# A change to a kernel

A Trainium2 kernel in raw Bass. Each change is traced through the code before it is run; then its result is given, and at the end why.

## The kernel

This version passes the check below. Parts that the changes do not touch are left out, as marked.

~~~python
from contextlib import ExitStack
import numpy as np
import concourse.bass as bass
from concourse import mybir
F32 = mybir.dt.float32
F32R = mybir.dt.float32r
BF16 = mybir.dt.bfloat16
ALU = mybir.AluOpType
ACT = mybir.ActivationFunctionType
AX_X = mybir.AxisListType.X
P = 128
ROUND = 12582912.0
WHOLE = 8388608.0
LN_EPS = 1e-5
RMS_EPS = 1e-6
A8_EPS = 1e-5
U8_EPS = 1e-8
DVE_STEPS = 21
POOL_STEPS = 7
class Steps:
    def __init__(self, sem, per):
        self.sem, self.per = sem, per
        self.base = self.n = 0
        self.round = None
    def begin(self, b):
        if self.round is None:
            self.base = self.n
        self.n, self.round = 0, b
    def end(self):
        assert self.n == self.per, (self.n, self.per)
    def link(self, eng, ins):
        self.n += 1
        ins.then_inc(self.sem, 1)
        done = self.n if self.round is None else self.round * self.per + (self.base + self.n)
        eng.wait_ge(self.sem, done)
def xattn_ffn_kernel(nc, A, x3_dram, out):
    B, T, D = A["x"].shape
    S = A["ctx"].shape[2]
    INNER = A["wq0"].shape[1]
    F = A["f0w1T"].shape[1]
    H = 16
    DH0 = INNER // H
    DH1 = D // H
    DC = D // P
    IC = INNER // P
    FC = F // P
    KT = 3
# ... lines 48 to 54 stand in the diff
    CW = CH * T
    assert NCH * CH == B and CW <= 512
    assert B * D <= IC * SE + KT * INNER + 3 * KT * D and NCH * DC * CW <= 4 * DC * INNER
    G = H
    PAIRS = H // 2
    HEADS1 = [8 * c + n for c in range(DC) for n in (0, 4, 2, 6, 1, 5, 3, 7)]
    with ExitStack() as ctx:
        def sb(name, shape, dt=F32):
            return ctx.enter_context(nc.sbuf_tensor(name, shape, dt))
        def sem(name):
            return ctx.enter_context(nc.semaphore(name))
        ps = ctx.enter_context(nc.psum_tensor("ps", [P, 4, 512], F32))
        pt = ctx.enter_context(nc.psum_tensor("pt", [P, 2, 512], F32))
        pa = ctx.enter_context(nc.psum_tensor("pa", [P, 2, 512], F32))
        pt_b0, pt_b1 = (pt[:, n, :].bitcast(BF16) for n in range(2))
        pa_b0 = pa[:, 0, :].bitcast(BF16)
        ident = sb("ident", [P, P])
        identb = sb("identb", [P, P], BF16)
        ones = sb("ones", [P, P])
        mask1 = sb("mask1", [P, 4])
        nhalf = sb("nhalf", [P, KT * H])
        lneps = sb("lneps", [P, 1])
        whole = sb("whole", [P, 2])
        bo = sb("bo", [T, D])
        ropq = sb("ropq", [T, 2, DH1])
        ropk = sb("ropk", [SK, KT, 2, DH1])
        nwq = sb("nwq", [T, 2, DH1])
        nwk = sb("nwk", [SK, 2, DH1])
        with nc.sbuf_tensor("last_weights", [P, 2, DC * INNER], F32) as wqo0:
            pass
        wq0 = sb("wq0", [P, DC, INNER])
        wo0_hi = sb("wo0_hi", [P, IC, D], F32R)
        with nc.sbuf_tensor("w3", [P, 2, DC * F], F32) as w3_room:
            pass
        w3 = [w3_room[:, n, :] for n in range(2)]
        wk0 = [sb(f"wk0_{n}", [P, DC, INNER], F32R) for n in ("hi", "lo")]
        wv0 = [sb(f"wv0_{n}", [P, DC, INNER], F32R) for n in ("hi", "lo")]
        wkv1 = [sb(f"wkv1_{n}", [P, DC, 2 * D], F32R) for n in ("hi", "lo")]
        wq1 = sb("wq1_sb", [P, DC, D])
        wo1 = sb("wo1_sb", [P, DC, D])
        f0w1 = sb("f0w1_q", [P, DC, F], BF16)
        f0w2 = sb("f0w2_q", [P, FC, D], BF16)
        convw = sb("convw", [P, FC, 3])
        convb = sb("convb", [P, FC])
        wmean = sb("wmean", [P, 8])
        with nc.sbuf_tensor("f1w_room", [P, DC * F], F32) as f1w_room:
            pass
        prob_last = sb("prob_last", [P, 4 * SE])
        q0_lo = sb("q0_lo", [P, SPLIT, T], F32R)
        sb("f1w_rest", [P, DC * F - 4 * SE - SPLIT * T])
        f1w1 = f1w_room[:, 0:DC * F // 2].bitcast(BF16).rearrange("p (c f) -> p c f", c=DC)
        f1w2 = f1w_room[:, DC * F // 2:DC * F].bitcast(BF16).rearrange("p (f d) -> p f d", f=FC)
        f1b1 = sb("f1b1", [P, FC])
        f1b2 = sb("f1b2", [P, DC])
        with nc.sbuf_tensor("stage", [P, 2, 2048], F32) as stage_room:
            pass
        stage = [stage_room[:, n, :] for n in range(2)]
        oT_lo = sb("oT_lo", [P, IC, T], F32R)
        k0_split = [sb("k0_split", [P, 2, SE], F32R)]
        q0_hi = sb("q0_hi", [P, SPLIT, T], F32R)
        sb("spare", [P, 2048 - IC * T - 2 * SE - SPLIT * T])
        wo0_lo = sb("wo0_lo", [P, IC, D], F32R)
        xin = sb("xin", [T, D])
        xbo = sb("xbo", [T, D])
        craw = sb("craw", [P, DC, S])
        cT = [sb(f"cT_{n}", [P, DC, SE], F32R) for n in ("hi", "lo")]
        k0_size, v0_size, k1_size = IC * SE, KT * INNER, KT * D
        room = sb("room", [P, k0_size + v0_size + 3 * k1_size])
        kT0 = room[:, 0:k0_size].rearrange("p (c s) -> p c s", c=IC)
        v0 = room[:, k0_size:k0_size + v0_size].rearrange("p (k n) -> p k n", k=KT)
        k1, k1a, k1b = (room[0:SK, k0_size + v0_size + n * k1_size:k0_size + v0_size + (n + 1) * k1_size]
                        .rearrange("p (k d) -> p k d", k=KT) for n in range(3))
        x3_all = room[0:T, 0:B * D].rearrange("p (b d) -> p b d", b=B)
        EARLY = min((k0_size + v0_size) // D, B - CH - 1)
        with nc.sbuf_tensor("q_room", [P, 2 * IC * T], F32) as q_room:
            pass
        q0 = sb("q0", [P, IC, T])
        q1 = sb("q1", [P, 4, T])
        q1_hi = sb("q1_hi", [P, 4, T], F32R)
        xn0T = sb("xn0T", [P, DC, T])
        xn2T = sb("xn2T", [P, DC, T])
        prob_first = sb("prob", [T, 4, S])
        prob_rings = [prob_first[:, :, :], prob_last[0:T, 0:4 * S].rearrange("p (h s) -> p h s", h=4)]
        def prob(p, n):
            return prob_rings[p % 4 // 2][:, 2 * (p % 2) + n, :]
        probT = sb("probT", [SK, 8, KT, T])
        def flat(t, dt=F32):
            names = "abcde"[: len(t.shape) - 1]
            v = t[:] if len(names) == 1 else t[:].rearrange(f"p {' '.join(names)} -> p ({' '.join(names)})")
            return v.bitcast(dt)
        with nc.sbuf_tensor("hq3_room", [P, IC * T], F32) as hq3_room:
            pass
        oT = sb("oT", [P, IC, T], F32R)
        oT1 = sb("oT1", [P, DC, T])
        x1 = sb("x1", [T, D])
        x2 = sb("x2", [T, D])
        x3 = sb("x3", [T, D])
        xn = sb("xn", [T, D])
        xn0 = sb("xn0", [T, D])
        xr = sb("xr", [T, D])
        xq = sb("xq", [T, D], BF16)
        xqT = sb("xqT", [P, DC, T], BF16)
        st = sb("st", [T, 4, 8])
        am = sb("am", [T, 8])
        diag = sb("diag", [T, T])
        rb = sb("rb", [P, T])
        with nc.sbuf_tensor("hp", [P, FC, T + 2], F32) as hp, nc.sbuf_tensor("z", [P, FC, T], F32) as z, \
                nc.sbuf_tensor("th", [P, FC, T], F32) as th:
# ... lines 163 to 169 stand in the diff
        krs = sb("krs", [SK, 3, KT * H])
        qsq = hr[:, 0:D]
        q1b = sb("q1b", [T, D])
        qrs = sb("qrs", [T, 3, H])
        kT1 = sb("kT1", [P, DC, SE])
        v1 = sb("v1", [SK, KT, H // 2, 4, DH1])
        nmx = sb("nmx", [T, 2 * H])
        rsum = sb("rsum", [T, 2 * H])
        rinv = sb("rinv", [T, 2 * H])
        mr = sb("mr", [T, B, 2])
        mx3 = sb("mx3", [T, B])
        t8 = sb("t8", [P, 16, FC])
        wnat = [flat(wqo0, BF16)[:, n * DC * F:(n + 1) * DC * F] for n in range(2)]
        xqT3 = flat(wqo0, BF16)[:, 0:NCH * DC * CW].rearrange("p (c d n) -> p c d n", c=NCH, d=DC)
        scaled = flat(prob_first)[:, 0:CH * D].rearrange("p (c d) -> p c d", c=CH)
        outc = flat(probT)[0:T, 0:CH * D].rearrange("p (c d) -> p c d", c=CH)
        row_scale = flat(z)[0:T, 0:2 * B].rearrange("p (n b) -> p n b", n=2)
        x3n = hr[:, :].rearrange("p (c d) -> p c d", c=CH)
        xq3 = hq[:, :].rearrange("p (c d) -> p c d", c=CH)
        hrel = [stage[n % 2][:, n // 2 * 2 * CW:(n // 2 + 1) * 2 * CW].rearrange("p (c n) -> p c n", c=2)
                for n in range(4)]
        hq3 = [flat(room, BF16)[:, n:n + HT * CW].rearrange("p (f n) -> p f n", f=HT)
               for room, n in ((q_room, 0), (q_room, HT * CW), (hp, 0), (hq3_room, 0))]
        hidden_a = [ps[:, 0:2, 0:CW], ps[:, 2:4, 0:CW], pt[:, 0:2, 0:CW]]
        hidden_b = hidden_a[0:2]
        mxh = flat(th)[:, 0:NCH * FC].rearrange("p (c f) -> p c f", f=FC)
        row2 = flat(th)[0:T, NCH * FC:NCH * FC + 2 * D].rearrange("p (n d) -> p n d", n=2)
        dg2 = flat(z)[:, 2 * B:2 * B + 2 * D].rearrange("p (n d) -> p n d", n=2)
        stage_half, hi_half, lo_half = ([v[:, :, n * INNER // 2:(n + 1) * INNER // 2] for n in range(2)]
                                        for v in (stage[0].rearrange("p (c n) -> p c n", c=DC), wk0[0], wk0[1]))
        names = (
            "const_in wk0_in wk0b_in wv0_in wkv1_in f0w1_in f0w2_in late_in w_hi w_lo ident_ready zeros_ready "
            "wsum_ready wsum_done w_scale w_round w_clip w_quant wo0_in wo0_hi wo0_lo f1w1_in f1w2_in "
            "x_in ctx_in cT_hi cT_lo k0_ready k0_sb v0_ready v0_sb var0 rstd0 xn0_ready xT0_ready xT0_sb "
            "q0_ready q0_sb k0_hi k0_lo k1_hi k1_lo hp_zero xbo_ready scores maxed exped recip normed pT pT_even pT_odd pv o_sb o1_sb o_lo wo_ready x1_ready "
            "var1 rstd1 xq_ready diag_ready xqT_ready rb_ready xqT_sb rb_sb kv1_ready kv1_sb h_ready h_sb conv0 "
            "conv_ready tanh_ready y_ready yT_ready am_ready hr_ready hq_ready hqT_ready hqT_sb ffn_ready x2_ready "
            "var2 rstd2 xn2_ready xn2T_ready xn2T_sb q1_ready q1_sq q1_var q1_rstd q1_read q1_rope q1_norm q1T_ready q1_sb q1_sb_act "
            "k1_sq k1_var k1_rope k1T_ready k1T_sb wo1_ready x3_ready x3_out dve_steps pool_steps "
            "dve_end wT_ready wT_sb rstd3 g_ready g_used x3_in x3_last scales3 xn3_ready xq3_ready xq3T_ready xq3T_sb hA_ready "
            "hA_max row_ready row_sb hB_ready hB_relu hB_q o3_ready o3_scaled x3b_ready o3_sum o3_low o3_high"
        ).split()
        s = {n: sem(n) for n in names}
        block = ctx.enter_context(nc.Block())
        AHEAD = 2
        ROWS = ((0, 64), (64, T))
        LEAD = 4
        def v0_bank(i):
            return (ps[0:SK, 1, :], ps[0:SK, 2, :], ps[0:SK, 3, :], ps[0:SK, 3, :], pt[0:SK, 1, :], pa[0:SK, 0, :])[i]
        OPENING, MIDDLE, CLOSING = range(3)
        def pair_of(i, part):
            if part == OPENING:
                return 0, i
            if part == CLOSING:
                return 1, i
            if i < LEAD:
                return 0, i
            return (1, i - LEAD) if i < LEAD + PAIRS else (0, i - PAIRS)
        def by_rows(i, part):
            return i % 2 == 1 and i + 1 + AHEAD < (G if part == MIDDLE else PAIRS)
        def third_room(i, part):
            first = LEAD + 2 if part == MIDDLE else 0
            return part != OPENING and by_rows(i, part) and first < i < first + PAIRS - 2
        pt_upper = pt[0:SK, 0, 0:2 * KT * 64]
        def pt_lower(i, part):
            return (pa[0:SK, 0, :] if third_room(i, part) else pt[0:SK, 1, :])[:, 0:2 * KT * (T - 64)]
        def whole_bank(i, n, part):
            return 1 - n if third_room(i - 1, part) else n
        def at(i, part, b):
            return i if part == OPENING else b * G + (PAIRS + i)
        @block.sync
        def _(sp):
            def load_w(dst, src, name):
                sp.dma_start(dst, src).then_inc(s[name], 16)
            def load_ctx(k):
                sp.dma_start(craw[:], A["ctx"][k].rearrange("(c p) s -> p c s", p=P)).then_inc(s["ctx_in"], 16)
            def load_x(k):
                sp.dma_start(xin[:], A["x"][k]).then_inc(s["x_in"], 16)
            wk0_half = [A["wk0"].rearrange("(c p) n -> p c n", p=P)[:, :, n * INNER // 2:(n + 1) * INNER // 2] for n in range(2)]
            load_w(stage_half[0], wk0_half[0], "wk0_in")
# ... lines 250 to 308 left out
        def _(pe):
# ... lines 310 to 321 left out
            def k0_terms(j, first=0, end=len(TERMS)):
                return exact3(ps[:, (j + 1) % 4, 0:SE], lambda l, c: wk0[l][:, c, j * P:(j + 1) * P],
# ... lines 324 to 350 left out
            def scores(i, part, b):
# ... lines 352 to 354 left out
                j = p - (IC - SPLIT)
                if layer == 0 and part == MIDDLE and j >= 0:
                    pe.wait_ge(s["k0_lo"], b * (SPLIT + 1) + (SPLIT + 1))
                    for q, e in ((q0_hi, 1), (q0_lo, 0), (q0_hi, 0)):
                        for n in range(2):
                            rows = slice(DH0 * n, DH0 * n + DH0)
                            last = pe.matmul(ps[0:T, 2 * (i % 2) + n, 0:SE], q[rows, j, :], k0_split[j][rows, e, :],
# ... lines 362 to 364 left out
                if layer == 1 and p >= HT:
                    for q, e in ((q1_hi, 1), (q1_lo, 0), (q1_hi, 0)):
                        for n in range(2):
                            h = HEADS1[2 * p + n]
                            rows = slice(64 * (h % 8 // 4), 64 * (h % 8 // 4) + 64)
                            last = pe.matmul(ps[0:T, 2 * (i % 2) + n, 0:SE], q[rows, h % 4, :], k1_split[rows, e, :],
# ... lines 371 to 515 left out
            def rest(b, last_batch):
# ... lines 517 to 529 left out
                else:
                    idle_products(14, ps[:, 1, 0:SE])
# ... lines 532 to 551 left out
                else:
                    idle_products(28, ps[:, 1, 0:SE])
# ... lines 554 to 564 left out
                else:
                    idle_products(10, ps[:, 1, 0:SE])
# ... lines 567 to 588 left out
                else:
                    idle_products(8, ps[:, 1, 0:SE])
# ... lines 591 to 607 left out
                else:
                    idle_products(12, ps[:, 1, 0:SE])
# ... lines 610 to 644 left out
            idle_products(12, pt[:, 0, 0:SE])
# ... lines 646 to 667 left out
            idle_products(14, ps[:, 1, 0:SE])
# ... lines 669 to 693 left out
            idle_products(14, pa[:, 1, 0:SE])
# ... lines 695 to 730 left out
        def _(act):
# ... lines 732 to 736 left out
            def k0_copy(k, pieces):
                for j in pieces:
                    act.wait_ge(s["k0_ready"], k * IC + (j + 1))
                    copy(kT0[:, j, :], ps[:, (j + 1) % 4, 0:SE]).then_inc(s["k0_sb"], 1)
# ... lines 741 to 782 left out
                    if part == OPENING and i in (1, 5):
                        weight_shift(i // 5)
                    if part == OPENING and i == 3:
                        weight_round(1)
                    if part == OPENING and i == 6:
                        act.wait_ge(s["wo0_in"], 16)
                        copy(wo0_hi[:], stage[1].rearrange("p (c n) -> p c n", c=IC)).then_inc(s["wo0_hi"], 1)
                    if part == MIDDLE and i == LEAD + PAIRS + 2:
                        o1_copy(part, b)
                    if part == OPENING and i == count - 2:
                        o0_copy(at(HT, part, b))
                    if i >= 1:
                        turned(i - 1, part, b)
                    if i + AHEAD < count:
                        exps(i + AHEAD, part, b)
                        if part == MIDDLE and i == 0:
                            v0_copy(b + 1, [5])
                        if part == MIDDLE and i == 3:
                            query_copies(b)
                        if part == MIDDLE and i == 4:
                            query_upper(b)
                        if part == MIDDLE and i == 5:
                            o0_copy(at(HT, part, b))
                    elif part != CLOSING:
                        kv1_copy(k, i - (count - 2))
                turned(count - 1, part, b)
                if part != CLOSING:
                    kv1_copy(k, 2)
                else:
                    o1_copy(part, b)
            def query_upper(b):
                act.wait_ge(s["q0_sb"], b * 2 + 4)
                copy(q0_hi[:], q0[:, IC - SPLIT:IC, :]).then_inc(s["k0_hi"], 1)
            def key_upper(b, j):
                act.wait_ge(s["k0_sb"], b * IC + 2 * IC)
                copy(k0_split[j][:, 0, :], kT0[:, IC - SPLIT + j, :]).then_inc(s["k0_hi"], 1)
            def key1_upper(b):
                act.wait_ge(s["k1T_sb"], b * DC + DC)
                copy(k1_split[:, 0, :], kT1[:, 1, :]).then_inc(s["k1_hi"], 1)
            def query_copies(b):
                act.wait_ge(s["q1T_ready"], b * DC + DC)
                for m in range(4):
                    ins = act.activation(q1_hi[:, m, :], pa[:, 1, T:2 * T], ACT.Copy, scale=mask1[:, m:m + 1])
                ins.then_inc(s["q1_sb_act"], 1)
            def o0_copy(done):
                act.wait_ge(s["pv"], done)
                copy(oT[:, 0:HT, :], pa[:, 0, 0:HT * T].rearrange("p (j t) -> p j t", j=HT)).then_inc(s["o_sb"], 1)
            def o1_copy(part, b):
                act.wait_ge(s["pv"], at(PAIRS + (LEAD if part == MIDDLE else 0), part, b))
                copy(oT1[:], pa[:, 1, 0:DC * T].rearrange("p (j t) -> p j t", j=DC)).then_inc(s["o1_sb"], 1)
            def rest(b, last_batch):
                if not last_batch:
                    ctx_hi(b + 1)
                act.wait_ge(s["pv"], at(G, MIDDLE, b - 1))
                copy(oT[:, HT:IC, :], pa[:, 1, 0:HT * T].rearrange("p (j t) -> p j t", j=HT)).then_inc(s["o_sb"], 1)
                if not last_batch:
                    k0_copy(b + 1, range(0, 4))
                act.wait_ge(s["xqT_ready"], b + 1)
                copy(xqT[:], pt_b0[:, 0:DC * T].rearrange("p (c t) -> p c t", c=DC)).then_inc(s["xqT_sb"], 1)
                act.wait_ge(s["rb_ready"], b + 1)
                copy(rb[:], pa[:, 1, 0:T]).then_inc(s["rb_sb"], 1)
                if not last_batch:
                    k0_copy(b + 1, [4])
                for j in range(FC):
                    if j % HT == 0:
                        act.wait_ge(s["h_sb"], b * 2 + (j // HT + 1))
                    act.activation(z[:, j, :], hp[:, j, 0:T], ACT.Identity, bias=convb[:, j:j + 1],
                                   scale=convw[:, j, 0:1]).then_inc(s["conv0"], 1)
                if not last_batch:
                    k0_copy(b + 1, [5, 6])
                for n in range(2):
                    act.wait_ge(s["conv_ready"], b * 2 + (n + 1))
                    act.activation(th[:, HT * n:HT * n + HT, :], z[:, HT * n:HT * n + HT, :], ACT.Tanh, scale=0.5)\
                        .then_inc(s["tanh_ready"], 1)
                    if n == 0 and not last_batch:
                        k0_copy(b + 1, [7])
                if not last_batch:
                    v0_copy(b + 1, [0, 1])
                    x0_copy(b + 1)
                act.wait_ge(s["am_ready"], b + 1)
# ... lines 863 to 870 stand in the diff
                        .then_inc(s["hqT_sb"], 1)
                for c in range(DC):
                    act.wait_ge(s["k1T_ready"], b * DC + (c + 1))
# ... lines 874 to 880 stand in the diff
                if not last_batch:
                    exps(0, MIDDLE, b)
                act.wait_ge(s["q1_read"], b + 1)
                act.activation(qsq, pa[0:T, 0, 0:D], ACT.Square, scale=st[:, 2, 2:3]).then_inc(s["q1_sq"], 1)
                if not last_batch:
                    exps(1, MIDDLE, b)
                    v0_copy(b + 1, [4])
                else:
                    query_copies(b)
                    for i in range(AHEAD):
                        exps(i, CLOSING, b)
            def weight_round(n):
                act.wait_ge(s["w_scale"], n + 1)
                act.activation(stage[1 - n], stage[1 - n], ACT.Identity, bias=whole[:, 0:1],
                               scale=wmean[:, (3, 6)[n]:(3, 6)[n] + 1]).then_inc(s["w_round"], 1)
            act.wait_ge(s["wk0_in"], 16)
            copy(hi_half[0], stage_half[0]).then_inc(s["w_hi"], 1)
            act.wait_ge(s["zeros_ready"], 1)
            ctx_hi(0)
            act.wait_ge(s["wk0b_in"], 16)
            copy(hi_half[1], stage_half[1]).then_inc(s["w_hi"], 1)
            act.wait_ge(s["wv0_in"], 16)
            copy(flat(wv0[0], F32R), stage[1]).then_inc(s["w_hi"], 1)
            k0_copy(0, range(4))
            act.wait_ge(s["wkv1_in"], 16)
            copy(flat(wkv1[0], F32R), stage[0][:, 0:DC * 2 * D]).then_inc(s["w_hi"], 1)
            k0_copy(0, range(4, 8))
            v0_copy(0, [0, 1])
            x0_copy(0)
            v0_copy(0, [2, 3])
            weight_round(0)
            v0_copy(0, [4, 5])
            for i in range(AHEAD):
                exps(i, OPENING, 0)
            attention(OPENING, 0)
            with act.Fori(0, B - 1) as b:
                rest(b, False)
                attention(MIDDLE, b)
            rest(B - 1, True)
            attention(CLOSING, B - 1)
            for n, w in enumerate((f1w1, f1w2)):
                for c in range(DC):
                    act.wait_ge(s["wT_ready"], 2 * n + c + 1)
                    src = ps[:, 2 * n + c, :].bitcast(BF16)
                    if n == 0:
                        copy(w[:, c, :], src).then_inc(s["wT_sb"], 1)
                    else:
                        copy(w[:, :, c * P:(c + 1) * P], src.rearrange("p (f d) -> p f d", f=FC))\
                            .then_inc(s["wT_sb"], 1)
            def centre(c):
                for n in range(CH):
                    row = x3_all[:, bass.ds(c * CH + n, 1), :].rearrange("p a d -> p (a d)")
                    act.activation(x3n[:, n, :], row, ACT.Relu,
                                   bias=row_scale[:, 1, bass.ds(c * CH + n, 1)],
                                   scale=row_scale[:, 0, bass.ds(c * CH + n, 1)]).then_inc(s["xn3_ready"], 1)
            def xqT3_copy(c):
                act.wait_ge(s["xq3T_ready"], c + 1)
                copy(xqT3[:, bass.ds(c, 1), :, :].rearrange("p a d n -> p (a d) n"),
                     pa_b0[:, 0:DC * CW].rearrange("p (d n) -> p d n", d=DC)).then_inc(s["xq3T_sb"], 1)
            act.wait_ge(s["x3_in"], 32)
            act.wait_ge(s["scales3"], 1)
            centre(0)
            with act.Fori(0, NCH - 2) as c:
                xqT3_copy(c)
                act.wait_ge(s["xq3_ready"], c + 1)
                centre(c + 1)
            xqT3_copy(NCH - 2)
            act.wait_ge(s["x3_last"], 16)
            act.wait_ge(s["xq3_ready"], NCH - 1)
            centre(NCH - 1)
            xqT3_copy(NCH - 1)
            act.wait_ge(s["scales3"], 2)
            def relu(c, i):
                u = c * 4 + i
                act.wait_ge(s["hB_ready"], u + 1)
                if u >= 4:
                    act.wait_ge(s["hB_q"], u - 1)
                for f in range(2):
                    n = 2 * i + f
                    act.activation(hrel[u % 4][:, f, :], hidden_b[u % 2][:, f, :], ACT.Relu,
# ... lines 961 to 969 left out
        def _(dve):
# ... lines 971 to 1039 left out
            def query_rest(b):
                dve.wait_ge(s["k0_hi"], b * (SPLIT + 1) + (SPLIT + 1))
                dve.wait_ge(s["q0_sb"], b * 2 + 4)
                dve.tensor_tensor(q0_lo[:], q0[:, IC - SPLIT:IC, :], q0_hi[:].bitcast(F32), ALU.subtract)\
                    .then_inc(s["k0_lo"], 1)
            def key_rest(b, j):
                dve.wait_ge(s["k0_hi"], b * (SPLIT + 1) + (j + 1))
                dve.tensor_tensor(k0_split[j][:, 1, :], kT0[:, IC - SPLIT + j, :], k0_split[j][:, 0, :].bitcast(F32),
                                  ALU.subtract).then_inc(s["k0_lo"], 1)
# ... lines 1049 to 1051 left out
                dve.tensor_tensor(oT_lo[:, part, :], pa[:, half, 0:HT * T].rearrange("p (j t) -> p j t", j=HT),
                                  oT[:, part, :].bitcast(F32), ALU.subtract).then_inc(s["o_lo"], 1)
            def k1_squares(b, t):
                dve.wait_ge(s["kv1_sb"], b * KT + (t + 1))
                dve.tensor_reduce(krs[:, 0, t * H:(t + 1) * H], k1a[:, t, :].rearrange("p (h e) -> p h e", e=DH1),
                                  AX_X, ALU.add).then_inc(s["k1_sq"], 1)
            def quantise(dst, src, tmp, b):
                link(dve.tensor_reduce(am[:, 0:1], src, AX_X, ALU.max, apply_absolute_value=True))
                dve.wait_ge(s["rstd1"], b + 1)
                link(dve.tensor_scalar(am[:, 0:1], am[:, 0:1], st[:, 1, 2:3], A8_EPS, ALU.mult, ALU.max))
                link(dve.reciprocal(am[:, 1:2], am[:, 0:1]))
                link(dve.tensor_scalar(am[:, 1:2], am[:, 1:2], st[:, 1, 2:3], 127.0, ALU.mult, ALU.mult))
                link(dve.tensor_scalar(tmp, src, am[:, 1:2], ROUND, ALU.mult, ALU.add))
                return dve.tensor_scalar(dst, tmp, ROUND, 127.0, ALU.subtract, ALU.min)
            def ternary(n, part):
                w, (m, r) = stage[1 - n], ((2, 3), (5, 6))[n]
                if part == 0:
                    dve.wait_ge(s[("f0w1_in", "f0w2_in")[n]], 16)
                    dve.tensor_reduce(wmean[:, n:n + 1], w, AX_X, ALU.add, apply_absolute_value=True)\
                        .then_inc(s["wsum_ready"], 1)
                elif part == 1:
                    dve.wait_ge(s["wsum_done"], n + 1)
                    link(dve.tensor_scalar(wmean[:, m:m + 1], pa[:, 1, n:n + 1], 1.0 / (F * D), 1e-5, ALU.mult,
                                           ALU.max))
                    dve.reciprocal(wmean[:, r:r + 1], wmean[:, m:m + 1]).then_inc(s["w_scale"], 1)
                else:
                    dve.wait_ge(s["w_round"], n + 1)
                    dve.tensor_scalar(w, w, ROUND - 1.0, ROUND + 1.0, ALU.max, ALU.min).then_inc(s["w_clip"], 1)
            def x3_step(n, b):
                if n == 0:
                    dve.wait_ge(s["wo1_ready"], b + 1)
                    dve.wait_ge(s["x3_out"], b * 16 + 16)
                    dve.tensor_tensor(x3[:], ps[0:T, 3, 0:D], x2[:], ALU.add).then_inc(s["x3_ready"], 1)
                elif n == 1:
                    dve.wait_ge(s["x3_ready"], b + 2)
                    dve.tensor_reduce(mx3[:, bass.ds(b, 1)], x3[:], AX_X, ALU.max)
                elif n == 2:
                    link(dve.bn_stats(st[:, 3, 2:8], x3[:]))
                elif n == 3:
                    carry_wait()
                    link(dve.bn_aggr(st[:, 3, 0:2], st[:, 3, 2:8]))
                else:
                    link(dve.tensor_copy(mr[:, bass.ds(b, 1), :].rearrange("p a c -> p (a c)"), st[:, 3, 0:2]))
            def scales(n, part):
                w, rows, width = ((w3[0], FC, D), (w3[1], DC, F))[n]
                by_row = w.rearrange("p (r d) -> p r d", r=rows)
                if part == 0:
                    dve.wait_ge(s["f1w2_in" if n else "f1w1_in"], 16)
                    link(dve.tensor_reduce(t8[:, 8, 0:rows], by_row, AX_X, ALU.max, apply_absolute_value=True))
                    link(dve.tensor_scalar(t8[:, 6 + n, 0:rows], t8[:, 8, 0:rows], U8_EPS, 1.0 / 127.0, ALU.max,
                                           ALU.mult))
                    link(dve.reciprocal(t8[:, 8, 0:rows], t8[:, 6 + n, 0:rows]))
                elif part == 1:
                    link(dve.tensor_tensor(by_row, by_row, t8[:, 8, 0:rows].unsqueeze(2).to_broadcast([P, rows, width]),
                                           ALU.mult))
                else:
                    dve.tensor_scalar(wnat[n], w, ROUND, ROUND, ALU.add, ALU.subtract).then_inc(s["dve_end"], 1)
            def attention(part, b, last_middle=False):
                count = G if part == MIDDLE else PAIRS
                k = 0 if part == OPENING else b + 1
                for i in range(count):
                    if part == OPENING and i == count - 1:
                        dve.wait_ge(s["wo0_hi"], 1)
                        dve.tensor_tensor(wo0_lo[:], stage[1].rearrange("p (c n) -> p c n", c=IC), wo0_hi[:].bitcast(F32),
                                              ALU.subtract).then_inc(s["wo0_lo"], 1)
                    if part == OPENING and i in (1, 2, 4):
                        ternary(1, (1, 2, 4).index(i))
                    if i + AHEAD < count:
                        row_max(i + AHEAD, part, b)
                    if part == MIDDLE and i == 0:
                        query_scale(b, 0)
                    if i + 1 < count:
                        row_sum(i + 1, part, b)
                    if part == MIDDLE and i == 0:
                        query_masks(b)
                    if i >= 1:
                        turned(i - 1, part, b)
                    if part == MIDDLE and i == 1:
                        query_scale(b, 1)
                    if part == CLOSING and i == 0:
# ... lines 1132 to 1138 stand in the diff
                if part == OPENING:
                    dve.wait_ge(s["w_quant"], 2)
                if part != CLOSING:
                    if part == OPENING:
                        values_lo(k, 0)
                    k1_squares(k, 0)
                    if last_middle:
                        scales(0, 0)
                    k1_squares(k, 1)
                turned(count - 1, part, b)
                if last_middle:
                    scales(0, 1)
                if part != CLOSING:
                    k1_squares(k, 2)
                    dve.wait_ge(s["k1_sq"], k * KT + KT)
                    dve.tensor_scalar(krs[:, 1, :], krs[:, 0, :], 1.0 / DH1, RMS_EPS, ALU.mult, ALU.add)\
                        .then_inc(s["k1_var"], 1)
                if part == MIDDLE:
                    for n in range(5):
                        x3_step(n, b)
            def rest(b, last_batch):
                values_lo(b, 1)
                if not last_batch:
                    dve.wait_ge(s["x_in"], b * 16 + 32)
                    moments(xin[:], 0, b + 1)
                else:
                    dve.tensor_scalar(mr[:, 0:B - 1, 1], mr[:, 0:B - 1, 1], LN_EPS, None, ALU.add)\
                        .then_inc(s["dve_end"], 1)
                    scales(0, 2)
                dve.wait_ge(s["wo_ready"], b + 1)
                dve.wait_ge(s["xbo_ready"], b + 1)
                dve.tensor_tensor(x1[:], pa[0:T, 0, 0:D], xbo[:], ALU.add).then_inc(s["x1_ready"], 1)
                dve.wait_ge(s["x1_ready"], b + 1)
                moments(x1[:], 1, b)
                centre(xn[:], x1[:], 1, b)
                quantise(xq[:], xn[:], xr[:], b).then_inc(s["xq_ready"], 1)
                link(dve.tensor_scalar(am[:, 2:3], am[:, 0:1], wmean[0:T, 2:3], 1.0 / 127.0, ALU.mult, ALU.mult))
                dve.tensor_scalar(diag[:], ident[0:T, 0:T], am[:, 2:3], None, ALU.mult).then_inc(s["diag_ready"], 1)
                if not last_batch:
                    dve.wait_ge(s["xT0_ready"], b + 1)
                    normalise(xn0[:], xin[:], 0, b + 1).then_inc(s["xn0_ready"], 1)
                dve.wait_ge(s["rb_sb"], b + 1)
                dve.wait_ge(s["hp_zero"], b + 1)
                for n in range(2):
                    dve.wait_ge(s["h_ready"], b * 2 + (n + 1))
                    dve.tensor_tensor(hp[:, HT * n:HT * n + HT, 1:T + 1],
                                      pt[:, n, 0:HT * T].rearrange("p (j t) -> p j t", j=HT),
                                      rb[:].unsqueeze(1).to_broadcast([P, HT, T]), ALU.mult).then_inc(s["h_sb"], 1)
                dve.wait_ge(s["h_sb"], b * 2 + 2)
                for n in range(2):
                    for tap in (1, 2):
                        for j in range(HT * n, HT * n + HT):
                            if tap == 1:
                                dve.wait_ge(s["conv0"], b * FC + (j + 1))
                            ins = dve.scalar_tensor_tensor(z[:, j, :], hp[:, j, tap:tap + T], convw[:, j, tap:tap + 1],
                                                           z[:, j, :], ALU.mult, ALU.add)
                        if tap == 1:
                            link(ins)
                        else:
                            ins.then_inc(s["conv_ready"], 1)
                for n in range(2):
                    dve.wait_ge(s["tanh_ready"], b * 2 + (n + 1))
                    half = slice(HT * n * T, (HT * n + HT) * T)
                    dve.scalar_tensor_tensor(flat(th)[:, half], flat(th)[:, half], 1.0, flat(z)[:, half], ALU.add,
                                             ALU.mult).then_inc(s["y_ready"], 1)
                for n, m in ((0, 3), (1, 6)):
                    dve.wait_ge(s["yT_ready"], b * 2 + (n + 1))
                    ins = dve.tensor_reduce(am[:, m:m + 1], pa[0:T, n, :], AX_X, ALU.max, apply_absolute_value=True)
                    if n == 0:
                        link(ins)
                        ins = dve.tensor_scalar(am[:, m:m + 1], am[:, m:m + 1], 2 * A8_EPS, None, ALU.max)
                link(ins)
                link(dve.tensor_scalar(am[:, 3:4], am[:, 3:4], am[:, 6:7], 1.0 / 127.0, ALU.max, ALU.mult))
                dve.reciprocal(am[:, 4:5], am[:, 3:4]).then_inc(s["am_ready"], 1)
                dve.wait_ge(s["am_ready"], b + 1)
                lo, hi = slice(0, F // 2), slice(F // 2, F)
                link(dve.tensor_scalar(hr[:, lo], pa[0:T, 0, :], am[:, 4:5], ROUND, ALU.mult, ALU.add))
                dve.tensor_scalar(hq[:, lo], hr[:, lo], ROUND, 127.0, ALU.subtract, ALU.min).then_inc(s["hq_ready"], 1)
                dve.wait_ge(s["hr_ready"], b + 1)
                dve.tensor_scalar(hq[:, hi], hr[:, hi], ROUND, ROUND, ALU.add, ALU.subtract).then_inc(s["hq_ready"], 1)
# ... lines 1219 to 1226 stand in the diff
                dve.scalar_tensor_tensor(x2[:], pt[0:T, 0, 0:D], am[:, 5:6], x1[:], ALU.mult, ALU.add)\
                    .then_inc(s["x2_ready"], 1)
                dve.wait_ge(s["x2_ready"], b + 1)
                moments(x2[:], 2, b)
                dve.wait_ge(s["var2"], b + 1)
# ... lines 1232 to 1238 stand in the diff
                    scales(1, 1)
                if not last_batch:
                    row_sum(0, MIDDLE, b)
                dve.wait_ge(s["q1_ready"], b + 1)
                dve.wait_ge(s["rstd2"], b + 1)
                dve.scalar_tensor_tensor(q1b[:].rearrange("p (h e) -> p h e", h=H),
                                         pa[0:T, 0, 0:D].rearrange("p (h e) -> p h e", h=H), st[:, 2, 2:3],
                                         ropq[:, 0:1, :].to_broadcast([T, H, DH1]), ALU.mult, ALU.mult)
                q = pa[0:T, 0, 0:D].rearrange("p (h o e) -> p h o e", h=H, o=2)
                sin = ropq[:, 1:2, :].rearrange("p a (o e) -> p a o e", o=2)
                dve.tensor_tensor(xr[:].rearrange("p (h o e) -> p h o e", h=H, o=2), q[:, :, ::-1, :],
                                  sin.to_broadcast([T, H, 2, DH1 // 2]), ALU.mult).then_inc(s["q1_read"], 1)
                dve.wait_ge(s["q1_read"], b + 1)
                dve.scalar_tensor_tensor(q1b[:], xr[:], st[:, 2, 2:3], q1b[:], ALU.mult, ALU.add)\
                    .then_inc(s["q1_rope"], 1)
                query_squares(b)
                if not last_batch:
                    row_max(1, MIDDLE, b)
                else:
                    for c in range(DC):
                        query_scale(b, c)
                    query_masks(b)
                    for i in range(AHEAD):
                        row_max(i, CLOSING, b)
                    row_sum(0, CLOSING, b)
            dve.memset(cT[0][:, :, S:SE].bitcast(F32), 0.0)
            dve.memset(cT[1][:, :, S:SE].bitcast(F32), 0.0)
            dve.memset(nhalf[:], -0.5)
            dve.memset(lneps[:], LN_EPS).then_inc(s["xq3T_sb"], 1)
            dve.memset(x3[:], 0.0).then_inc(s["x3_out"], 16)
            dve.memset(xr[:], 0.0).then_inc(s["x3_ready"], 1)
            dve.memset(am[:], 0.0).then_inc(s["o3_low"], 16)
            dve.memset(xn[:], 0.0).then_inc(s["o3_high"], 16)
            dve.memset(diag[:], 0.0).then_inc(s["hA_max"], 2)
            dve.memset(rb[:], 0.0).then_inc(s["hB_q"], 2)
            dve.memset(mx3[:], 0.0).then_inc(s["o3_scaled"], 2)
            dve.memset(rsum[:], 0.0).then_inc(s["o3_sum"], 2)
            dve.memset(whole[:, 0:1], ROUND)
            dve.memset(whole[:, 1:2], -ROUND)
            dve.memset(ones[:], 1.0)
            dve.memset(kT1[:, :, S:SE], 0.0)
            dve.memset(hp[:], 0.0).then_inc(s["zeros_ready"], 1)
            dve.wait_ge(s["zeros_ready"], 1)
            for n in range(2):
                dve.wait_ge(s["w_hi"], n + 1)
                dve.tensor_tensor(lo_half[n], stage_half[n], hi_half[n].bitcast(F32), ALU.subtract).then_inc(s["w_lo"], 1)
            dve.wait_ge(s["w_hi"], 3)
            dve.tensor_tensor(flat(wv0[1], F32R), stage[1], flat(wv0[0]), ALU.subtract).then_inc(s["w_lo"], 1)
            dve.wait_ge(s["x_in"], 16)
            moments(xin[:], 0, 0)
            normalise(xn0[:], xin[:], 0, 0).then_inc(s["xn0_ready"], 1)
            dve.wait_ge(s["w_hi"], 4)
            dve.tensor_tensor(flat(wkv1[1], F32R), stage[0][:, 0:DC * 2 * D], flat(wkv1[0]), ALU.subtract)\
                .then_inc(s["w_lo"], 1)
            dve.wait_ge(s["ident_ready"], 16)
            link(dve.tensor_copy(identb[:], ident[:]))
            dve.wait_ge(s["const_in"], 144)
            for rope, w in ((ropq[:].unsqueeze(1), nwq), (ropk[:], nwk)):
                n, k = rope.shape[0], rope.shape[1]
                link(dve.tensor_tensor(rope, rope, w[:].unsqueeze(1).to_broadcast([n, k, 2, DH1]), ALU.mult))
            ternary(0, 0)
            q0_copy(0, 0)
            q0_copy(0, 1)
            ternary(0, 1)
            ternary(0, 2)
            for i in range(AHEAD):
                row_max(i, OPENING, 0)
            row_sum(0, OPENING, 0)
            attention(OPENING, 0)
            with dve.Fori(0, B - 2) as b:
                step.begin(b)
                rest(b, False)
                attention(MIDDLE, b)
                step.end()
            step.begin(B - 2)
            rest(B - 2, False)
            attention(MIDDLE, B - 2, True)
            rest(B - 1, True)
            attention(CLOSING, B - 1)
            scales(1, 2)
# ... lines 1319 to 1534 left out
    S = ctx_1024.shape[1]
# ... lines 1536 to 1573 left out
~~~

## The check

Each version is built for the chip and then run in the instruction-level simulator with its race detector on. The run must end, and the outputs must be finite and agree with the reference within bounds. A version can fail by a data race, a semaphore race, a deadlock, NaN or inf, wrong values, a read of memory that it has not written, or a refusal by the build. The simulator fills memory that was never written with NaN and refuses most reads of bytes that still belong to an earlier tile.

## Change 1, to the kernel above

~~~diff
--- before.py
+++ after.py
@@ -48,7 +48,7 @@
     SK = S // KT
     SE = S + S % 2
     HT = 4
-    SPLIT = 3
+    SPLIT = 1
     assert SK * KT == S and SK <= P and IC == 8 and FC == 8 and DC == 2 and HT * T <= 512
     CH = 4
     NCH = B // CH
@@ -163,7 +163,6 @@
             pass
         k1_split = sb("k1_split", [P, 2, SE], F32R)
         q1_lo = sb("q1_lo", [P, 4, T], F32R)
-        k0_split += [sb(f"k0_split{n}", [P, 2, SE], F32R) for n in range(1, SPLIT)]
         hr = sb("hr", [T, F])
         hq = sb("hq", [T, F], BF16)
         hqT = sb("hqT", [P, FC, T], BF16)
@@ -863,8 +862,6 @@
                 act.activation(hr[:, F // 2:F], pa[0:T, 1, :], ACT.Copy, scale=am[:, 4:5]).then_inc(s["hr_ready"], 1)
                 if not last_batch:
                     v0_copy(b + 1, [2])
-                    key_upper(b, 0)
-                    key_upper(b, 1)
                 for n, bank in enumerate((pt_b0, pt_b1)):
                     act.wait_ge(s["hqT_ready"], b * 2 + (n + 1))
                     copy(hqT[:, HT * n:HT * n + HT, :], bank[:, 0:HT * T].rearrange("p (c t) -> p c t", c=HT))\
@@ -874,7 +871,7 @@
                     copy(kT1[:, c, 0:S], pa[:, c, 0:S]).then_inc(s["k1T_sb"], 1)
                 key1_upper(b)
                 if not last_batch:
-                    key_upper(b, 2)
+                    key_upper(b, 0)
                     v0_copy(b + 1, [3])
                 act.wait_ge(s["xn2T_ready"], b + 1)
                 copy(xn2T[:], pt[:, 0, 0:DC * T].rearrange("p (c t) -> p c t", c=DC)).then_inc(s["xn2T_sb"], 1)
@@ -1132,7 +1129,7 @@
                         key1_rest(b)
                     if part == MIDDLE and i == 4 or part == CLOSING and i == 0:
                         query1_rest(b)
-                    if part == MIDDLE and i == 10:
+                    if part == MIDDLE and i == 5:
                         query_rest(b)
                     if part == MIDDLE and i == 6:
                         values_lo(k, 0)
@@ -1219,8 +1216,6 @@
                 link(dve.tensor_scalar(am[:, 5:6], am[:, 3:4], wmean[0:T, 5:6], 0.5, ALU.mult, ALU.mult))
                 if not last_batch:
                     q0_copy(b + 1, 0)
-                    key_rest(b, 0)
-                    key_rest(b, 1)
                 else:
                     scales(1, 0)
                 dve.wait_ge(s["ffn_ready"], b + 1)
@@ -1232,7 +1227,7 @@
                 dve.tensor_scalar(xn[:], x2[:], st[:, 2, 0:1], None, ALU.subtract).then_inc(s["xn2_ready"], 1)
                 if not last_batch:
                     row_max(0, MIDDLE, b)
-                    key_rest(b, 2)
+                    key_rest(b, 0)
                     key1_rest(b)
                     q0_copy(b + 1, 1)
                 else:
~~~

### Trace

1. The diff, hunk by hunk.
   - `SPLIT = 3` becomes 1. This resizes `q0_hi`, `q0_lo`, `f1w_rest` and `spare`, and changes `IC - SPLIT` from 5 to 7. The waits on `k0_hi`/`k0_lo` go from 4 to 2 per batch.
   - The extra `k0_split1` and `k0_split2` tensors go.
   - ACT drops two early `key_upper` calls, and the later `key_upper(b, 2)` becomes `(b, 0)`.
   - In MIDDLE, DVE runs `query_rest` at i == 5, not 10.
   - DVE drops two `key_rest` calls beside `q0_copy(b + 1, 0)`, and the later one becomes `(b, 0)`.

2. Shapes. `k0_split` has one entry and every call passes j = 0. `kT0[:, IC - SPLIT + j, :]` is piece 7. `q0[:, 7:8, :]` is [P, 1, T], matching `q0_hi` and `q0_lo`. In `scores`, `j = p - 7` reaches 0 only at p = 7, so no index passes the list's end.

3. Space and overlays. `f1w_rest` is `DC * F - 4 * SE - SPLIT * T` and `spare` is `2048 - IC * T - 2 * SE - SPLIT * T`, so both element sums stay 2048. `wo0_lo` therefore still starts at `stage[1]` by element count. Both fillers grow by 2T and the total falls by two `[P, 2, SE]` tensors. T is not printed, so any padding of odd sizes cannot be computed here.

4. Semaphore counts. ACT adds one `k0_hi` in `key_upper(b, 0)` and one in `query_upper(b)`: 2 per batch. For b = 0 the values are 1 and 2, for b = 1 they are 3 and 4, and batch B-2 ends at 2B-2. `key_rest` waits for `b * 2 + 1` and `query_rest` for `b * 2 + 2`. DVE adds `k0_lo` once in each, and PE waits for `b * 2 + 2`. All increments of each semaphore come from one in-order engine, so each threshold has one meaning.

5. Can DVE at i = 5 block on `query_upper`, which ACT runs at i = 4? At i = 5 DVE first does `row_max(7)`, `row_sum(6)` and `turned(4)`. ACT issues `exps(6)` just before `query_upper`, whose only wait is `q0_sb >= b * 2 + 4`, met by the two `q0_copy(b + 1, ...)` calls in DVE's `rest`. Nothing ACT needs at that point lies behind `query_rest`, so there is no cycle.

6. Does the moved key copy deadlock? ACT does `key1_upper`, then `key_upper(b, 0)`. The latter waits for `k0_sb >= b * 8 + 16`, and ACT's own `k0_copy` calls for 0-3, 4, 5-6 and 7 have supplied these. DVE's `key_rest(b, 0)` stands where `(b, 2)` stood, with the same neighbours, and closes on that increment.

7. Which product changes path? MIDDLE maps i = 12..15 to layer 0, pairs 4..7. Pairs 5 and 6 (i = 13, 14) now leave the split branch; pair 7 at i = 15 waits for `k0_lo`. The plain branch is left out, but it already serves OPENING's eight pairs and pairs 0..4 here. Pieces 5 and 6 of `kT0` are written in ACT's `rest`, far ahead of the exponentials and probT copies PE consumes before i = 13. `q0[:, 4:8]` is likewise written before DVE's MIDDLE maxima.

8. Overwrite of those direct reads. The next `kT0` copies need `k0_ready` from PE, and `q0_copy` serves a later PE projection. The Trainium skill's TensorE page says matmuls start and complete in program order, so those later signals come after the scores at i = 13 and 14. The final `x3_all` load also covers `kT0`; its wait is left out. Its early region also includes `v0`, needed by the pv products after these scores, but a split of that load cannot be checked.

9. Earlier write of `q0_lo`. Its previous readers are PE's products at i = 15 of the last batch. DVE has since taken their maxima and consumed later PE results in `rest`, so i = 5 is safely after them. `prob_last` is a separate allocation beside it. `q0_hi` is still written at ACT's i = 4.

10. Removed waits. DVE loses two `k0_hi` waits before `ffn_ready`, but that product needs `hqT_sb` from later ACT copies. ACT loses only waits on its own `k0_sb`. `k0_split[0]` is now rewritten later in `rest`, which gives its old PE reader more room. No `link` call was added or removed, so `DVE_STEPS` holds at 21.

11. Values. The split pair keeps hi·lo, lo·hi and hi·hi over both halves. Pairs 5 and 6 use the full fp32 operands as OPENING does, so accuracy should not fall.

12. Weighing. No certain fault appears. The riskiest new access is PE's direct read of `kT0` and `q0` for pairs 5 and 6, closed by in-order PE completion ahead of the next `k0_ready`. Hidden waits on the x3 load and size padding leave some doubt. A pass is expected.

Verdict before the run: it passes the check (chance of passing: 84 in 100).

### Result

The version failed with a data race.

~~~text
RaceCondition: Single-core race (core 0)
WRITE(th) without proper synchronization with prior op WRITE(hr) which is Activation instruction #3283, but this WRITE is only synchronized with Activation instructions through #3280.
Prior Instruction I-3128 : ACT Activation out=[dt.float32@hr_set+512:[[1024, 112], [1, 256]]] in=[dt.float32@room_set:R[Activation_tmp_3116][[8384, 112], [1, 256]], dt.float32@z_set:R[Activation_tmp_3122][[896, 112], [1, 1]], dt.float32@z_set:R[Activation_tmp_3126][[896, 112], [1, 1]], 0] func=ActivationFunctionType.Relu  update:S[xn3_ready]++1
Current Instruction I-4378 : DVE TensorReduce wait:S[hA_ready]>=1 out=[dt.float32@th_set:[[896, 128], [1, 2]]] in=[dt.float32@ps_set:[[2048, 128], [512, 2], [1, 448]]] op=AluOpType.max axis=AxisListType.X  update:S[hA_max]++1
~~~

## Trying a fix

The message pairs the third ReLU row of `centre(0)`, ACT #3283 at `hr+512`, with DVE's first `hA_max` reduction into `mxh` at the start of `th`; DVE is synchronised only through ACT #3280. The deleted `k0_split +=` line sets this off. `hp`, `z` and `th` take 912 + 896 + 896 = 2704 floats. Later tensors reuse their released space. With SE = 376, `k1_split`, `q1_lo` and the two deleted tensors took 752 + 448 + 2 * 752 = 2704, so `hr` began just past `th`. It now begins at 1200; `hr+512` covers 1712 to 1968, over `th` at 1808. `hr` also overlaps `z` (`row_scale`, `dg2`), and `hq` overlaps `th`. A filler of `4 * SE` floats before `hr` restores every address. One wait would leave the other overlaps.

~~~diff
--- before.py
+++ after.py
@@ -164,4 +164,5 @@
         k1_split = sb("k1_split", [P, 2, SE], F32R)
         q1_lo = sb("q1_lo", [P, 4, T], F32R)
+        sb("hp_z_th_rest", [P, 4 * SE])
         hr = sb("hr", [T, F])
         hq = sb("hq", [T, F], BF16)
~~~

The filler ends at float 2704, the end of `th`, so `hr` and `hq` share no bytes with `z` or `th`. Total space returns to that of the passing kernel, and nothing writes the filler. The count of waits is untouched. The remaining risk is the direct reads of `kT0` and `q0` by pairs 5 and 6, since the early x3 load over `kT0` has a left-out wait. The final stage was already reached, so a pass is likely. Chance of passing: 88 in 100.

The patched version passed the check.

The run confirms that restoring the space before `hr` removes the race and that no other fault shows; it was not run on a chip. The patch cures the fault and gives up the space freed by the deleted tensors. Two details are wrong. "third ReLU row of `centre(0)`": its `room_set` address is in a register, pointing to `centre(c + 1)` in the `Fori`. "`row_scale`": it ends at 912 + 2B, below 1200; only `dg2` is overlapped.

## Why change 1 failed

A `with` whose body is `pass` gives its bytes to the allocations that follow, while its names stay usable as views. The code must then keep two users of the same bytes apart: by layout where both values must survive, otherwise by layout or by ordering, such as waits. Here layout did it: the two extra `k0_split` tensors covered the rest of the room, and no wait stood in for them.

A chip is exposed too. The Trainium skill's architecture overview says engines run in parallel and unsynchronised access to the same memory is a real hazard. A late Relu could replace a hidden maximum (not run).

The trace in hindsight. Step 3 stopped short. It noted that "the total falls by two `[P, 2, SE]` tensors" and treated this only as a space sum. It did not ask what lay beneath the removed tensors or what would slide into their place. Step 1 listed their removal, but no step visited `hp`, `z`, `th` and `hr` as neighbours. Step 12 was therefore wrong to call the direct read of `kT0` and `q0` the riskiest new access.

The printed code was enough to find the overlap. Most of DVE's closing code is left out, so the missing wait is known from the message. The diff context shows the `pass` closing the room before `k1_split`, and `mxh` and `row2` are views of `th` while `x3n` is a view of `hr`.
The new `hr` starts at 2·SE + 4T, and the rooms end at 24T + 16. They overlap whenever SE < 10T + 8. `SK <= P` with KT = 3 keeps SE at 384 or less, and `ROWS = ((0, 64), (64, T))` puts T above 64, so the overlap is certain. The patched version removes it.

Step 7 also erred, without effect on the result: `row_max(0, MIDDLE, b)` precedes `q0_copy(b + 1, 1)`, which likely writes the upper half of `q0`, so that half is not written before all MIDDLE maxima.

To carry over. When a change removes or shrinks an allocation placed over a closed `with nc.sbuf_tensor(...)` room whose views stay in use, recompute the offset of every later tensor and check which live views it now covers.
